# A change to a kernel

A Trainium2 kernel in raw Bass for eight cores. Each change is traced through the code before it is run; then its result is given, and at the end why.

## The inputs

From the reference program:

~~~python
kernel_name = 'mk_seq_postln_d2_jaxref_r8_3ec474'
~~~

The reference program's inputs, by name, type and shape, before any split over the cores:

~~~text
L0_attn_x: float32 [2, 1024, 128]
L0_attn_Wq: float32 [128, 128]
L0_attn_Wk: float32 [128, 128]
L0_attn_Wv: float32 [128, 128]
L0_attn_Wo: float32 [128, 128]
L0_attn_bo: float32 [128]
L0_ffn_q_w: float32 [128, 128]
L0_ffn_q_b: float32 [128]
L0_ffn_k_w: float32 [128, 64]
L0_ffn_k_b: float32 [64]
L0_ffn_v_w: float32 [128, 64]
L0_ffn_v_b: float32 [64]
L0_ffn_o_w: float32 [128, 128]
L0_ffn_o_b: float32 [128]
L0_ffn_router_w: float32 [128, 8]
L0_ffn_router_b: float32 [8]
L0_ffn_w1: float32 [8, 128, 256]
L0_ffn_b1: float32 [8, 256]
L0_ffn_w2: float32 [8, 256, 128]
L0_ffn_b2: float32 [8, 128]
L1_attn_Wq: float32 [16, 128, 64]
L1_attn_Wk: float32 [16, 128, 64]
L1_attn_Wv: float32 [16, 128, 64]
L1_attn_proj_w: float32 [128, 1024]
L1_attn_proj_b: float32 [128]
L1_ffn_gate_w: float32 [14, 128]
L1_ffn_w1: float32 [14, 128, 256]
L1_ffn_b1: float32 [14, 256]
L1_ffn_w2: float32 [14, 256, 128]
L1_ffn_b2: float32 [14, 128]
~~~

## The kernel

This version passes the check below. Parts that the changes do not touch are left out, as marked.

~~~python
from contextlib import ExitStack, contextmanager
import concourse.bass as bass
from concourse import mybir
F32 = mybir.dt.float32
F32R = mybir.dt.float32r
BF16 = mybir.dt.bfloat16
ALU = mybir.AluOpType
ACT = mybir.ActivationFunctionType
AX = mybir.AxisListType
P = 128
D = 128
B, S = 2, 1024
CORES = 8
SHARE = CORES // B
OWN = S // SHARE
OC = OWN // P
H = 16
BANK = 512
CB = BANK // P
CH = S // P
NB = S // BANK
G = 4
HG = H // G
HD = D // H
MROW = 0
# ... lines 26 to 29 left out
HS = 64
# ... lines 31 to 34 left out
class Phase:
    def __init__(self, nc, tag):
        self.nc, self.tag, self.buffers, self.semaphores = nc, tag, ExitStack(), []
    def sb(self, name, shape, dt=F32):
        return self.buffers.enter_context(self.nc.sbuf_tensor(f"{self.tag}_{name}", shape, dt))
    def sem(self, name):
        self.semaphores.append(self.nc.alloc_semaphore(name=f"{self.tag}_{name}"))
        return self.semaphores[-1]
    @contextmanager
    def block(self):
# ... lines 45 to 49 left out
class Banks:
    def __init__(self, ph, tensors):
        self.full = [ph.sem(f"bank{i}_full") for i in range(len(tensors))]
        self.free = [ph.sem(f"bank{i}_free") for i in range(len(tensors))]
        self.tensors = tensors
    def place(self, n):
        return n % len(self.tensors), n // len(self.tensors)
    def claim(self, pe, place):
        b, i = place
        if i:
            pe.wait_ge(self.free[b], i)
        return self.tensors[b]
    def filled(self, eng, place):
        b, i = place
        eng.wait_ge(self.full[b], i + 1)
        return self.tensors[b]
    def read(self, eng, place):
        b, i = place
        eng.wait_ge(self.free[b], i + 1)
class Kept:
    def __init__(self, nc, stack):
        def sb(name, shape, dt=F32):
            return stack.enter_context(nc.sbuf_tensor(name, shape, dt))
# ... lines 73 to 79 left out
        self.ident = sb("ident_sb", [P, P])
        self.identr = sb("identr", [P, P], F32R)
# ... lines 82 to 84 left out
        self.s_out = nc.alloc_semaphore(name="output_stored")
        self.s_ex1 = nc.alloc_semaphore(name="second_experts_loaded")
# ... lines 87 to 89 left out
    def keep_warm(self, pe, times, cols=BANK, bank=7):
        for _ in range(times):
# ... lines 92 to 94 left out
class HeadBuffers:
    def __init__(self, nc, stack, later):
        def sb(name, shape, dt=F32):
            return stack.enter_context(nc.sbuf_tensor(name, shape, dt))
        self.X = later.w1[:, 0:CB, :].rearrange("p e (c d) -> p (e c) d", d=D)
        self.XT = later.w1[:, CB:, :].rearrange("p e f -> p (e f)")
        self.qp = sb("qp", [P, G, S], F32R)
        self.hw = [sb(f"hw{i}", [P, 4, P]) for i in range(2)]
        self.hb = [sb(f"hb{i}", [P, 2]) for i in range(2)]
        self.vb = [sb(f"vb{i}", [P, D]) for i in range(2)]
        self.bo = sb("bo", [P, D])
        self.ob = sb("ob", [P, 1])
# ... lines 107 to 123 stand in the diff
    def place(self, ph):
        self.mf = ph.sb("mask", [P, P])
        self.s_id, self.s_w, self.s_m, self.s_pick, self.s_zero, self.s_clear, self.s_small = (ph.sem(x) for x in (
# ... lines 127 to 132 stand in the diff
        sp.dma_start(hb.X[:, 0:CB, :], xv[:, 0:CB, :]).then_inc(self.s_x[0], 16)
        sp.dma_start(K.ident[:], t["ident"]).then_inc(self.s_id, 16)
        sp.dma_start(hb.X[:, CB:, :], xv[:, CB:, :]).then_inc(self.s_x[1], 16)
# ... lines 136 to 150 stand in the diff
        pool.wait_ge(self.s_id, 16)
        pool.tensor_copy(K.identb[:], K.ident[:])
# ... lines 153 to 164 stand in the diff
    def tensor(self, pe):
        K, hb = self.K, self.hb
        pe.wait_ge(self.s_clear, 1)
        K.keep_warm(pe, 7, BANK - P)
        pe.wait_ge(self.s_id, 16)
        for n in range(NB):
            pe.wait_ge(self.s_x[n], 16)
            for c in range(CB):
                last = pe.transpose(K.bank(6 + n)[:, P * c:P * c + P], hb.X[:, CB * n + c, :], K.ident[:])
            last.then_inc(self.s_t, 1)
        pe.wait_ge(self.s_w, 48)
def project_phase(nc, K, hb, tag, layer, queries, load=None):
    ph = Phase(nc, tag)
    banks = Banks(ph, [K.bank(i) for i in range(6)])
    s_hi = ph.sem("hi_made")
    nq = queries.shape[1]
    width = min(BANK, nq)
    units = [(0, BANK * n, BANK) for n in range(NB)] + [(1, a, width) for a in range(0, nq, width)] + \
            [(2, BANK * n, BANK) for n in range(NB)]
    if load:
        load.place(ph)
        units.sort(key=lambda u: u[1])
# ... lines 187 to 195 stand in the diff
                load.tensor(pe)
            for n, (kind, a, cols) in enumerate(units):
                w = banks.claim(pe, banks.place(n))
                if load:
                    pe.wait_ge(load.s_xt, a // BANK + 1)
                if kind < 2:
                    last = pe.matmul(w[:, 0:cols], weights[:, kind, :], (queries if kind else hb.XT)[:, a:a + cols],
                                     start=True, stop=True)
                else:
                    for c in range(CB):
                        last = pe.matmul(w[:, P * c:P * c + P], hb.XT[:, a + P * c:a + P * c + P],
                                         weights[:, kind, :], start=True, stop=True)
                last.then_inc(banks.full[n % 6], 1)
        @block.scalar
        def _(act):
            if load:
                act.wait_ge(load.s_clear, 1)
                act.activation(K.table[:, 0:1], K.maskq[:, 0:1], ACT.Identity)
                act.wait_ge(load.s_w, 48)
            for n, (kind, a, cols) in enumerate(units):
                if kind < 2:
                    w = banks.filled(act, banks.place(n))
                    act.activation(hb.hi[kind][:, a:a + cols], w[:, 0:cols], ACT.Identity,
                                   bias=bias[:, kind:kind + 1]).then_inc(s_hi, 1)
        @block.vector
        def _(dve):
            if load:
                load.vector(dve)
                dve.wait_ge(load.s_w, 48)
                dve.wait_ge(load.s_zero, 1)
            for n, (kind, a, cols) in enumerate(units):
                w = banks.filled(dve, banks.place(n))
                if kind < 2:
                    dve.wait_ge(s_hi, rounded[n])
                    last = dve.scalar_tensor_tensor(hb.lo[kind][:, a:a + cols], w[:, 0:cols], bias[:, kind:kind + 1],
                                                    hb.hi[kind][:, a:a + cols].bitcast(F32), ALU.add, ALU.subtract)
                else:
                    c = a // P
                    last = dve.tensor_tensor(
                        hb.v[:, c:c + CB].rearrange("p c g (j r) -> p c (g j) r", r=32)[:, :, :, 0:HD],
                        w.rearrange("p (c h r) -> p c h r", c=CB, r=HD),
                        vb[:].rearrange("p (h r) -> p h r", r=HD).unsqueeze(1).broadcast_to([P, CB, H, HD]), ALU.add)
                last.then_inc(banks.free[n % 6], 1)
class Job:
    def __init__(self, g, q0, qw, causal):
        self.g, self.q0, self.qw, self.causal = g, q0, qw, causal
        self.chunks = range((q0 + qw) // P if causal else CH)
        self.halves = range(2 if self.chunks[-1] >= CB else 1)
# ... lines 244 to 251 left out
    def at(self, c, i):
        w = self.width(c)
        return slice(i * w, i * w + w)
    def ends_diagonal(self, i):
        c, j, heads = self.tiles[i]
        return self.causal and P * c >= self.q0 and j + heads == HG
    def keys(self, c, x):
        return min(BANK, self.q0 + P * c + P - BANK * x) if self.causal else BANK
# ... lines 260 to 266 stand in the diff
        total = sum((HG + HG) * job.width(c) for c in job.chunks)
        for c in job.chunks:
            for i, (chunk, _, heads) in enumerate(job.tiles):
                if chunk == c:
                    timed.append((n + done / total, ("score", n, i)))
                    done += heads * job.width(c)
            lagging.append(("weigh", n, c))
            if len(lagging) > LAG:
                timed.append((n + done / total, lagging.pop(0)))
                done += HG * job.width(c)
                if n and c == LAG - 1:
                    timed.append((n + done / total, ("out", n - 1, 0)))
    timed += [(last + 1.1, weigh) for weigh in lagging] + [(last + 1.5, ("out", last, 0))]
    for n, job in enumerate(jobs):
# ... lines 281 to 306 stand in the diff
    inv = [ph.sb(f"inv{i}", [P, widest]) for i in range(2)]
    ct = [ph.sb(f"ct{i}", [P, widest]) for i in range(2)]
    dn = ph.sb("dn", [P, 2, 16])
    rd = ph.sb("rd", [P, 16])
    inverses = [ph.sb(f"inverses{i}", [P, CB * HG]) for i in range(2)]
    rh = ph.sb("rh", [P, 2, 16], F32R)
    banks = Banks(ph, [K.bank(i) for i in range(WORK)])
    tiles = [K.bank(WORK + i) for i in range(TILES)]
    o_ps = K.bank(WORK + TILES)
    s_step = ph.sem("vector_step")
    s_mx = ph.sem("half_maxima")
    s_st, s_p, s_pv, s_oe = (ph.sem(x) for x in ("scores", "exp_done", "weighed", "outputs_read"))
    s_dn, s_rd, s_rr, s_ct = (ph.sem(x) for x in (
        "denominators_spread", "reciprocals", "reciprocals_back", "context"))
    s_ctc = [ph.sem(f"context_packed{i}") for i in range(2)]
    s_ahead = ph.sem("ahead")
    steps, last = attention_steps(jobs, late), len(jobs) - 1
# ... lines 324 to 350 stand in the diff
                    sp.dma_start(dn[:, n % 2, 0:qw // 32],
                                 oe[n % OUTPUTS][ONE::32, 0:qw].rearrange("j (a f) -> j a f", a=32)).then_inc(s_dn, 16)
                if kind == "reciprocal":
                    qw = jobs[n].qw
                    sp.wait_ge(s_rd, n + 1)
                    if n:
                        banks.read(sp, work["inverse", n - 1, 0])
                    for part in range(2):
                        sp.dma_start(rr[ONE + part::32, 0:qw].bitcast(F32).rearrange("j (a f) -> j a f", a=32),
                                     rh[:, part, 0:qw // 32].bitcast(F32)).then_inc(s_rr, 16)
                if kind == "out" and n == 0:
                    for dst, src in ahead:
                        sp.dma_start(dst, src).then_inc(s_ahead, 16)
                if kind == "inverse":
                    job = jobs[n]
                    sp.wait_ge(s_ct, n + 1)
                    for j in range(HG):
                        sp.dma_start(hb.ctc[HD * (HG * job.g + j):HD * (HG * job.g + j + 1), job.q0:job.q0 + job.qw],
                                     ct[n % 2][32 * j:32 * j + HD, 0:job.qw]).then_inc(s_ctc[n % 2], 16)
            for i in range(2):
                sp.wait_ge(s_ctc[i], 16 * HG * len(jobs[i:last - late + 1:2]))
            if ahead:
                sp.wait_ge(s_ahead, 16 * len(ahead))
        @block.gpsimd
# ... lines 375 to 382 stand in the diff
                    c = jobs[n].tiles[i][0]
                    x = pr[chunk_no[n, c] % RING][:, :, jobs[n].first(c):jobs[n].first(c) + P]
                    pool.wait_ge(s_p, chunk_tiles[n, c])
                    pool.affine_select(x, x, [[0, HG], [1, P]], ALU.is_ge, zero, base=0,
                                       channel_multiplier=-1).then_inc(s_sel, 1)
                if kind == "inverse":
                    job = jobs[n]
                    banks.read(pool, work[s])
                    if n >= 2:
                        pool.wait_ge(s_ctc[n % 2], 16 * HG * (n // 2))
                    pool.tensor_tensor(ct[n % 2][:, 0:job.qw], oe[n % OUTPUTS][:, 0:job.qw], inv[n % 2][:, 0:job.qw],
                                       ALU.mult).then_inc(s_ct, 1)
        @block.scalar
        def _(act):
# ... lines 397 to 418 stand in the diff
                if kind == "score":
                    job = jobs[n]
                    c, j, heads = job.tiles[i]
                    at, a, w = tile_no[n, i], job.first(c), job.width(c)
                    act.wait_ge(s_st, at + 1)
                    if chunk_no[n, c] >= RING:
                        act.wait_ge(s_pv, chunk_no[n, c] - RING + 1)
                    act.activation(pr[chunk_no[n, c] % RING][:, j:j + heads, a:a + w],
                                   tiles[at % TILES][:, 0:heads * w].rearrange("p (j q) -> p j q", q=w),
                                   ACT.Exp, scale=scale).then_inc(s_p, 1)
                if kind == "out":
                    act.wait_ge(s_pv, chunk_no[n, jobs[n].chunks[-1]] + 1)
                    if n >= OUTPUTS:
                        act.wait_ge(s_ct, n - OUTPUTS + 1)
                    act.activation(oe[n % OUTPUTS][:, 0:jobs[n].qw], o_ps[:, 0:jobs[n].qw], ACT.Copy).then_inc(s_oe, 1)
                if kind == "pack":
                    job, w = jobs[n], banks.filled(act, work[s])
                    r = slice(32 * job.g, 32 * job.g + 32)
                    act.activation(hb.ctc[r, job.q0:job.q0 + job.qw], w[r, 0:job.qw], ACT.Copy)\
                       .then_inc(banks.free[work[s][0]], 1)
                if kind == "inverse":
                    w = banks.filled(act, work[s])
                    if n >= 2:
                        act.wait_ge(s_ct, n - 1)
                    act.activation(inv[n % 2][:, 0:jobs[n].qw], w[:, 0:jobs[n].qw], ACT.Copy)\
                       .then_inc(banks.free[work[s][0]], 1)
        @block.vector
# ... lines 446 to 458 stand in the diff
                if kind == "spread":
                    w, qw = banks.filled(dve, work[s]), jobs[n].qw
                    if n - 2 > last - late:
                        banks.filled(dve, work["pack", n - 2, 0])
                    elif n >= 2:
                        dve.wait_ge(s_ctc[n % 2], 16 * HG * (n // 2))
                    dve.tensor_tensor(ct[n % 2][:, 0:qw], oe[n % OUTPUTS][:, 0:qw], w[:, 0:qw], ALU.mult)\
                       .then_inc(banks.free[work[s][0]], 1)
                if kind == "max":
                    job = jobs[n]
                    c, x, j, heads = job.maxima[i]
                    w, keys = banks.filled(dve, work[s]), job.keys(c, x)
                    mz = hb.mz[:, n % 2]
                    if n >= 2 and i == 0:
                        banks.filled(dve, work["top", n - 2, 0])
                    dst = mx[:, n % 2, c, x, j:j + heads] if len(job.halves) == 2 else \
# ... lines 475 to 483 left out
                    last_read.then_inc(banks.free[work[s][0]], 1)
                    if len(job.halves) == 2 and i == len(job.maxima) - 1:
                        for unit in range(max(0, i - WORK + 1), i + 1):
                            banks.read(dve, work["max", n, unit])
                        dve.tensor_tensor(mz[:, 0:job.qw // P, MROW::32], mx[:, n % 2, 0:job.qw // P, 0, :],
                                          mx[:, n % 2, 0:job.qw // P, 1, :], ALU.min).then_inc(s_mx, 1)
# ... lines 490 to 497 left out
                    dve.wait_ge(s_step, 2 * n + 2)
                    dve.tensor_tensor(rh[:, 1, 0:f], rd[:, 0:f], rh[:, 0, 0:f].bitcast(F32), ALU.subtract)\
                       .then_inc(s_rd, 1)
        @block.tensor
        def _(pe):
# ... lines 503 to 529 stand in the diff
                    c, x, j, heads = job.maxima[i]
                    w, keys = banks.claim(pe, work[s]), job.keys(c, x)
# ... lines 532 to 540 stand in the diff
                                         kpad[:, job.g, j + h, BANK * x:BANK * x + keys], start=True, stop=True)
                    last.then_inc(banks.full[work[s][0]], 1)
                if kind == "score":
                    job = jobs[n]
                    c, j, heads = job.tiles[i]
                    at, a, w = tile_no[n, i], job.first(c), job.width(c)
                    if i == 0:
                        banks.read(pe, work["top", n, 0])
                    if at >= TILES:
                        pe.wait_ge(s_p, at - TILES + 1)
# ... lines 551 to 554 left out
                if kind == "weigh":
                    job, c = jobs[n], i
                    a = job.first(c)
                    if (n, c) in selected:
                        pe.wait_ge(s_sel, selected[n, c] + 1)
# ... lines 560 to 568 left out
                if kind == "sums":
                    w = banks.claim(pe, work[s])
                    pe.wait_ge(s_oe, n + 1)
                    for c in range(jobs[n].qw // P):
                        last_pass = pe.matmul(w[:, HG * c:HG * c + HG], oe[n % OUTPUTS][:, P * c:P * c + P], hb.sums[:],
                                              start=True, stop=True)
                    last_pass.then_inc(banks.full[work[s][0]], 1)
                if kind == "spread":
                    w = banks.claim(pe, work[s])
                    banks.read(pe, work["sums", n, 0])
                    for c in range(jobs[n].qw // P):
                        for j in range(HG):
                            each = inverses[n % 2][:, HG * c + j:HG * c + j + 1].broadcast_to([P, 32])
                            last_pass = pe.matmul(w[32 * j:32 * j + 32, P * c:P * c + P], each, K.ident[:],
                                                  start=True, stop=True)
                    last_pass.then_inc(banks.full[work[s][0]], 1)
                if kind == "pack":
                    w, g, qw = banks.claim(pe, work[s]), jobs[n].g, jobs[n].qw
                    banks.read(pe, work["spread", n, 0])
                    pe.matmul(w[32 * g:32 * g + 32, 0:qw], hb.pack[:], ct[n % 2][:, 0:qw], start=True,
                              stop=True).then_inc(banks.full[work[s][0]], 1)
                if kind == "inverse":
                    w = banks.claim(pe, work[s])
                    pe.wait_ge(s_rr, 32 * (n + 1))
                    pe.matmul(w[:, 0:jobs[n].qw], hb.sel[:], rr[:, 0:jobs[n].qw], start=True,
                              stop=True).then_inc(banks.full[work[s][0]], 1)
WARM = 14
def norm_phase(nc, K, tag, X, XT, add, hb=None, out=None, split=False, router=None):
    ph = Phase(nc, tag)
# ... lines 598 to 600 left out
    cols = P * cb
    bias = hb.bo[:] if add == "context" else K.pb[:]
# ... lines 603 to 609 left out
    banks = Banks(ph, [K.bank(0), K.bank(1)])
# ... lines 611 to 615 left out
    with ph.block() as block:
        @block.sync
        def _(sp):
            if out is not None:
                ov = out.rearrange("(c p) d -> p c d", p=P)
                for n in range(nb):
                    sp.wait_ge(s_x, n + 1)
                    sp.dma_start(ov[:, cb * n:cb * n + cb, :], X[:, cb * n:cb * n + cb, :]).then_inc(K.s_out, 16)
                sp.wait_ge(K.s_out, 16 * nb)
        @block.gpsimd
        def _(pool):
            for n in range(nb):
                xs = X[:, cb * n:cb * n + cb, :]
                other = xs if add == "moe" else K.acc[:] if add == "clip" else bias.unsqueeze(1).broadcast_to([P, cb, D])
                pool.tensor_tensor(z[:, n], xs, other, ALU.add).then_inc(s_z, 1)
        @block.scalar
        def _(act):
# ... lines 633 to 645 left out
            for n in range(nb):
# ... lines 647 to 649 left out
                for c in range(cb):
                    last = act.activation(X[:, cb * n + c, :], z[:, n, c, :], ACT.Identity,
                                          bias=shift[:, n % 2, c:c + 1], scale=rs[:, n % 2, c:c + 1])
# ... lines 653 to 660 left out
        def _(dve):
            steps = [0]
# ... lines 663 to 709 left out
        def _(pe):
# ... lines 711 to 739 left out
def route_phase(nc, K, hb, tag, rw):
    ph = Phase(nc, tag)
# ... lines 742 to 744 left out
    with ph.block() as block:
        @block.tensor
        def _(pe):
            pe.matmul(w, hb.hw[1][:, 3, :], hb.ctc[:, 0:OWN], start=True, stop=True).then_inc(s_y, 1)
            pe.wait_ge(s_mt, 1)
            for c in range(OC):
                pe.matmul(K.bank(6)[:, P * c:P * c + rw.shape[1]], mt[:, P * c:P * c + P], rw[:], start=True, stop=True)
        @block.scalar
        def _(act):
            act.wait_ge(s_y, 1)
            act.activation(mt[:], w, ACT.Identity, bias=hb.ob[:]).then_inc(s_mt, 1)
            act.activation(K.xh[:], w, ACT.Identity, bias=hb.ob[:]).then_inc(s_xh, 1)
        @block.vector
        def _(dve):
            dve.wait_ge(s_mt, 1)
            dve.wait_ge(s_xh, 1)
            dve.tensor_tensor(K.xl[:], mt[:], K.xh[:].bitcast(F32), ALU.subtract)
class Experts:
    def __init__(self, nc, stack, tag, experts):
        def sb(name, shape, dt=F32):
            return stack.enter_context(nc.sbuf_tensor(f"{tag}_{name}", shape, dt))
# ... lines 766 to 778 left out
def experts_phase(nc, K, ex, tag, weights, floor, plus, ahead=(), later=(), split=False):
    ph = Phase(nc, tag)
# ... lines 781 to 796 left out
    s_ahead = ph.sem("ahead")
# ... lines 798 to 800 left out
    with ph.block() as block:
        @block.sync
        def _(sp):
            for dst, src in ahead:
                sp.dma_start(dst, src).then_inc(s_ahead, 16)
            for dst, src in later:
                sp.dma_start(dst, src).then_inc(K.s_ex1, 16)
            if ahead:
                sp.wait_ge(s_ahead, 16 * len(ahead))
        @block.gpsimd
        def _(pool):
            pool.memset(comb[:], 0.0).then_inc(s_comb, 1)
            for e in range(0 if split else E):
                pool.wait_ge(s_wh, e + 1)
                pool.tensor_tensor(ex.w1l[:, e, :], ex.w1[:, e, :], ex.w1h[:, e, :].bitcast(F32),
                                   ALU.subtract).then_inc(s_ws, 1)
        @block.scalar
        def _(act):
            for e in range(0 if split else E):
                act.activation(ex.w1h[:, e, :], ex.w1[:, e, :], ACT.Copy).then_inc(s_wh, 1)
            K.load_table(act, ACT.Exp)
            act.wait_ge(s_e, 1)
            act.activation(pb[:], lg[:], ACT.Exp).then_inc(s_s, 1)
            K.load_table(act, ACT.Gelu, 1)
            for e in range(E):
                w = up_banks.filled(act, up_banks.place(e))
                if e >= 2:
                    act.wait_ge(s_dn, e - 1)
                for f in range(FC):
                    last = act.activation(hid[e % 2][:, f, :], w[:, OWN * f:OWN * f + OWN], ACT.Gelu,
                                          bias=ex.b1[:, e, f:f + 1])
                    if f < FC - 1:
                        last.then_inc(s_g, 1)
                last.then_inc(up_banks.free[e % 3], 1)
                if e == 1:
                    act.wait_ge(s_ct, 1)
                    act.activation(combt[:], K.bank(7)[:, 0:OWN].rearrange("p (c t) -> p c t", c=OC),
                                   ACT.Copy).then_inc(s_ctr, 1)
# ... lines 839 to 915 left out
class RowWeights:
    def __init__(self, nc, stack):
        def sb(name, shape):
            return stack.enter_context(nc.sbuf_tensor(name, shape, F32))
# ... lines 920 to 930 left out
def row_steps():
    timed, lagging = [], []
# ... lines 933 to 956 left out
def rows_phase(nc, K, rw, tag, scale, spare, ex, loaded):
    ph = Phase(nc, tag)
# ... lines 959 to 964 left out
    ones = ph.sb("ones", [P, HS])
    mx = ph.sb("mx", [P, 2, CB, 2])
    mz = ph.sb("mz", [P, 2, CH, P], F32R)
    ri = ph.sb("ri", [P, BANK])
    on = [ph.sb(f"on{n}", [P, BANK]) for n in range(NP)]
    vd = [nc.dram_tensor(f"{tag}_values{i}", [P * H, HS], F32).ap() for i in range(OC)]
    banks = Banks(ph, [K.bank(i) for i in range(ROW_WORK)])
# ... lines 972 to 974 left out
    s_rnd, s_qd, s_kb = ph.sem("rounded"), ph.sem("queries_hi_twice"), ph.sem("keys_hi_twice")
    s_vd, s_v, s_mx = ph.sem("values_in_dram"), ph.sem("values_in_rows"), ph.sem("half_maxima")
    s_sel, s_wh = ph.sem("masked"), ph.sem("w1_rounded")
    s_st, s_p, s_pv, s_add, s_on = (ph.sem(x) for x in ("scores", "exp_done", "weighed", "added", "normalized"))
    steps = row_steps()
    work = {s: banks.place(n) for n, s in enumerate(s for s in steps if s[0] in ROW_WORK_STEPS)}
    TILES, UNITS = len(ROW_TILES), len(ROW_MAXIMA)
# ... lines 982 to 984 left out
    with ph.block() as block:
        @block.sync
        def _(sp):
            for kind, n, i in steps:
                if kind == "project" and i == 1:
                    sp.wait_ge(s_rnd, 8 * n + 4)
                    sp.dma_start(qa[n][HS:P, :].bitcast(F32), qa[n][0:HS, :].bitcast(F32)).then_inc(s_qd, 16)
                if kind == "project" and i == 3:
                    sp.wait_ge(s_rnd, 8 * n + 8)
                    sp.dma_start(kb[n][0:HS, :].bitcast(F32), ka[n][0:HS, :].bitcast(F32)).then_inc(s_kb, 16)
                if kind == "project" and i == 5:
                    for h in range(2):
                        banks.read(sp, work["project", n, 4 + h])
                    sp.dma_start(vd[n].rearrange("(x i) k -> x (i k)", i=H), vs[:]).then_inc(s_vd, 16)
                    sp.wait_ge(s_vd, 16 * (n + 1))
                    sp.dma_start(v[n], vd[n].rearrange("(c p) k -> p c k", p=P)).then_inc(s_v, 16)
        @block.gpsimd
        def _(pool):
            pool.memset(mz[:].bitcast(F32), 0.0).then_inc(s_const, 1)
            pool.memset(ones[:], 1.0).then_inc(s_const, 1)
            pool.wait_ge(s_const, 2)
            for i in range(OC):
                pool.memset(kb[i][HS:HS + 1, :].bitcast(F32), 1.0).then_inc(s_one, 1)
            pool.wait_ge(s_one, OC)
            zero, e = pool.to_reg(0.0), 0
            for n in range(NP):
                for c in range(CH):
                    x = (pr[c] if c else ps[n % 2])[:, 0:P]
                    pool.wait_ge(s_p, TILES * n + chunk_tiles[c])
                    pool.affine_select(x, x, [[1, P]], ALU.is_ge, zero, base=0, channel_multiplier=-1).then_inc(s_sel, 1)
                    if n and c < CH - 2 and e < ex.n:
                        if e == 0:
                            pool.wait_ge(K.s_ex1, loaded)
                        pool.tensor_copy(ex.w1h[:, e, :], ex.w1[:, e, :]).then_inc(s_wh, 1)
                        pool.wait_ge(s_wh, e + 1)
                        pool.tensor_tensor(ex.w1l[:, e, :], ex.w1[:, e, :], ex.w1h[:, e, :].bitcast(F32), ALU.subtract)
                        e += 1
        @block.scalar
        def _(act):
            K.load_table(act, ACT.Exp)
            for s in steps:
# ... lines 1026 to 1043 left out
                if kind == "score":
                    c, x = ROW_TILES[i]
                    a, b = row_tile(c, x)
                    at = TILES * n + i
# ... lines 1048 to 1053 left out
                    dst = pr[c][:, a - P * c:b - P * c] if c else ps[n % 2][:, a:b]
                    act.activation(dst, tiles[at % ROW_SCORES][:, 0:b - a], ACT.Exp, scale=scale).then_inc(s_p, 1)
        @block.vector
        def _(dve):
            dve.wait_ge(s_const, 2)
            for s in steps:
                kind, n, i = s
                if kind == "project" and ROW_PROJECTIONS[i][0] != "v":
                    what, h = ROW_PROJECTIONS[i]
                    w = banks.filled(dve, work[s])
                    hi, lo, rows = (ka, ka, slice(HS, P)) if what == "k" else (qa, qb, slice(0, HS))
# ... lines 1065 to 1070 left out
                if kind == "max":
# ... lines 1072 to 1075 left out
                    w, cols = banks.filled(dve, work[s]), min(BANK, P * (c + 1) - BANK * x)
                    dst = mx[:, n % 2, c - CB, x:x + 1] if c >= CB else mz[:, n % 2, c, HS:HS + 1]
# ... lines 1078 to 1109 left out
        def _(pe):
            for s in steps:
# ... lines 1112 to 1123 left out
                if kind == "max":
                    c, x = ROW_MAXIMA[i]
                    w, cols = banks.claim(pe, work[s]), min(BANK, P * (c + 1) - BANK * x)
# ... lines 1127 to 1145 left out
                if kind == "score":
                    c, x = ROW_TILES[i]
                    a, b = row_tile(c, x)
                    at, pair, s0 = TILES * n + i, n // 2, S * (n % 2)
# ... lines 1150 to 1153 left out
                    if at >= ROW_SCORES:
                        pe.wait_ge(s_p, at - ROW_SCORES + 1)
# ... lines 1156 to 1160 left out
                if kind == "weigh":
                    pe.wait_ge(s_sel, CH * n + i + 1)
# ... lines 1163 to 1172 left out
                if kind == "denominators":
# ... lines 1174 to 1181 left out
                    last.then_inc(banks.full[work[s][0]], 1)
                if kind == "out":
# ... lines 1184 to 1191 left out
                    last.then_inc(banks.full[work[s][0]], 1)
def build(nc, t):
    with ExitStack() as stack:
        K = Kept(nc, stack)
        ex0 = Experts(nc, stack, "ex0", E0)
        layer0 = ExitStack()
        hb = HeadBuffers(nc, layer0, ex0)
        project_phase(nc, K, hb, "project0", 0, hb.XT, Load(K, hb, t))
        small = [(hb.hw[1][:], t["hw1"]), (hb.hb[1][:], t["hb1"]), (hb.vb[1][:], t["vb1"].partition_broadcast(P)),
                 (hb.bo[:], t["bo0"].partition_broadcast(P)), (hb.ob[:], t["ob1"]), (hb.own[:], t["own"]),
# ... lines 1202 to 1212 stand in the diff
        with ExitStack() as layer1:
            ex1 = Experts(nc, layer1, "ex1", E1)
            rw = RowWeights(nc, layer1)
            second = ex1.loads(t, 1)
            ex1.split_buffers(nc, layer1)
            with ExitStack() as moe0:
                ex0.split_buffers(nc, moe0)
                experts_phase(nc, K, ex0, "moe0", K.router[0], 0.0, 1e-8, later=second,
                              ahead=[(rw.wq[:], t["wq2"]), (rw.wk[:], t["wk2"]),
# ... lines 1222 to 1227 left out
CAUSAL_ORDER = [(0, BANK, 0)] + [(BANK, BANK, g) for g in range(G)] + [(0, BANK, g) for g in range(1, G)]
def kernel(**inputs):
# ... lines 1230 to 1234 left out
    def head_columns(w, stride, hd):
        out = np.zeros(w.shape[:-1] + (H, HD), f32)
        out[..., :hd] = w.reshape(w.shape[:-1] + (H, stride))[..., :hd]
        return out.reshape(w.shape[:-1] + (H * HD,))
    def head_weights(wk, bk, wq, bq, wv, bv, wo, hd):
        return (np.stack([head_columns(wk, hd, hd), head_columns(wq, HD, hd), head_columns(wv, hd, hd),
                          head_columns(wo.T, hd, hd).T], axis=1),
                np.stack([head_columns(bk, hd, hd), head_columns(bq, HD, hd)], axis=1), head_columns(bv, hd, hd))
# ... lines 1243 to 1257 stand in the diff
                                 a["L0_ffn_v_b"], a["L0_ffn_o_w"][:lat], HD // 2)
    wq, wk, wv = (a[f"L1_attn_W{x}"].transpose(1, 0, 2) for x in "qkv")
# ... lines 1260 to 1268 stand in the diff
        "hw0": hw0, "hb0": hb0, "vb0": vb0, "bo0": a["L0_attn_bo"],
        "hw1": hw1, "hb1": hb1, "vb1": vb1, "ob1": a["L0_ffn_o_b"].reshape(D, 1),
        "rw0": a["L0_ffn_router_w"],
        "rb0": a["L0_ffn_router_b"],
        "rank0": np.tile(np.arange(E0, 0, -1, dtype=f32), (P, 1)),
        "wq2": wq.reshape(D, H * HS),
# ... lines 1275 to 1280 left out
        "rank1": np.tile(np.arange(E1, 0, -1, dtype=f32), (P, 1)),
    }
    for n, layer in enumerate(("L0_ffn", "L1_ffn")):
# ... lines 1284 to 1302 left out
~~~

## The check

Each version is built for the chip and then run in the instruction-level simulator with its race detector on. The run must end, and the outputs must be finite and agree with the reference within bounds. A version can fail by a data race, a semaphore race, a deadlock, NaN or inf, wrong values, a read of memory that it has not written, or a refusal by the build. The simulator fills memory that was never written with NaN and refuses most reads of bytes that still belong to an earlier tile.

## Change 1, to the kernel above

~~~diff
--- before.py
+++ after.py
@@ -107,17 +107,34 @@
         self.own = sb("own_sb", [P, SHARE])
         self.sums = sb("sums_sb", [P, HG])
         self.pack = sb("pack_sb", [P, 32])
-        self.rows = sb("rows_sb", [P, HG])
-        self.onerow = sb("onerow_sb", [P, HG + 1])
         self.hi = [sb(f"{x}hi", [P, S], F32R) for x in "kq"]
         self.lo = [sb(f"{x}lo", [P, S], F32R) for x in "kq"]
-        self.pick = sb("pick", [P, 4, G, P], F32R)
+        self.s_strip = [[[nc.alloc_semaphore(name=f"strips{layer}_{g}_{x}") for x in range(NB)] for g in range(G)]
+                        for layer in range(2)]
         self.kpad = sb("kpad", [P, G, HG, S], F32R)
         self.v = sb("v", [P, CH, G, P])
         self.mz = sb("mz", [P, 2, CB, P], F32R)
         self.rr = sb("rr", [P, BANK], F32R)
         self.sel = sb("sel_sb", [P, P], F32R)
         self.ctc = sb("ctc", [P, S])
+def copy_strips(sp, hb, layer, g, x, nq):
+    a = slice(BANK * x, BANK * x + BANK)
+    for j in range(HG):
+        head = slice(HD * (HG * g + j), HD * (HG * g + j) + HD)
+        for n, src in enumerate((hb.hi[0], hb.lo[0], hb.hi[0])):
+            r = 32 * j + HD * (n + 1)
+            sp.dma_start(hb.kpad[r:r + HD, g, j, a].bitcast(F32), src[head, a].bitcast(F32))\
+              .then_inc(hb.s_strip[layer][g][x], 16)
+    if BANK * x < nq:
+        a = slice(BANK * x, min(BANK * x + BANK, nq))
+        for j in range(HG):
+            head = slice(HD * (HG * g + j), HD * (HG * g + j) + HD)
+            for n, src in enumerate((hb.hi[1], hb.hi[1], hb.lo[1])):
+                r = 32 * j + HD * (n + 1)
+                sp.dma_start(hb.qp[r:r + HD, g, a].bitcast(F32), src[head, a].bitcast(F32))\
+                  .then_inc(hb.s_strip[layer][g][x], 16)
+def strips_copied(x, nq):
+    return 16 * (6 if BANK * x < nq else 3) * HG
 class Load:
     def __init__(self, K, hb, t):
         self.K, self.hb, self.t = K, hb, t
@@ -127,6 +144,7 @@
             "identity", "weights", "masks", "rounded_constants", "zeros", "mask_cleared", "constants"))
         self.s_x = [ph.sem(f"x{n}") for n in range(NB)]
         self.s_t, self.s_xt = ph.sem("transposed"), ph.sem("transposes_out")
+        self.s_planes, self.s_queries = ph.sem("first_planes_cleared"), ph.sem("queries_cleared")
     def sync(self, sp):
         K, hb, t = self.K, self.hb, self.t
         xv = t["x"].rearrange("(c p) d -> p c d", p=P)
@@ -136,15 +154,18 @@
         for dst, src in [(hb.hw[0][:], t["hw0"]), (hb.hb[0][:], t["hb0"]), (hb.vb[0][:], t["vb0"].partition_broadcast(P))]:
             sp.dma_start(dst, src).then_inc(self.s_w, 16)
         sp.dma_start(self.mf[:], t["mask"]).then_inc(self.s_m, 16)
-        small = [(hb.onerow[:], t["onerow"]), (hb.rows[:], t["rows"]), (hb.sums[:], t["sums"]), (hb.pack[:], t["pack"])]
-        for dst, src in small:
+        for dst, src in [(hb.sums[:], t["sums"]), (hb.pack[:], t["pack"])]:
             sp.dma_start(dst, src).then_inc(self.s_small, 16)
-        sp.wait_ge(self.s_small, 16 * len(small))
     def gpsimd(self, pool):
+        pool.memset(self.hb.qp[:].bitcast(F32), 0.0).then_inc(self.s_queries, 1)
         pool.memset(self.hb.v[:], 0.0).then_inc(self.s_zero, 1)
         pool.wait_ge(self.s_zero, 1)
         pool.memset(self.hb.v[:].rearrange("p c g (j r) -> p (c g j) r", r=32)[:, :, ONE:ONE + 1], 1.0)
-        t, rounded = self.t, [(self.hb.pick, "pick"), (self.K.identr, "ident"), (self.hb.sel, "sel")]
+        t, rounded = self.t, [(self.K.identr, "ident"), (self.hb.sel, "sel")]
+        pool.wait_ge(self.s_planes, 1)
+        for j in range(HG):
+            r = slice(32 * j + MROW, 32 * j + MROW + 1)
+            pool.dma_start(self.hb.kpad[r, 0, j, :], t["ones"]).then_inc(self.s_pick, 16)
         for dst, name in rounded:
             pool.dma_start(dst[:], t[name]).then_inc(self.s_pick, 16)
         K, hb = self.K, self.hb
@@ -153,12 +174,13 @@
         pool.wait_ge(self.s_m, 16)
         pool.wait_ge(self.s_clear, 1)
         pool.tensor_copy(K.maskq[:, BANK - P:], self.mf[:])
-        pool.wait_ge(self.s_pick, 16 * len(rounded))
+        pool.wait_ge(self.s_pick, 16 * (len(rounded) + HG))
     def vector(self, dve):
         K, hb = self.K, self.hb
         dve.memset(K.maskq[:], 0.0).then_inc(self.s_clear, 1)
         dve.memset(hb.mz[:].bitcast(F32), 0.0)
         dve.memset(hb.rr[:].bitcast(F32), 0.0)
+        dve.memset(hb.kpad[:, 0].bitcast(F32), 0.0).then_inc(self.s_planes, 1)
         for n in range(NB):
             dve.wait_ge(self.s_t, n + 1)
             dve.tensor_copy(hb.XT[:, BANK * n:BANK * n + BANK], K.bank(6 + n)).then_inc(self.s_xt, 1)
@@ -187,9 +209,26 @@
     weights, bias, vb = hb.hw[layer], hb.hb[layer], hb.vb[layer]
     rounded = [sum(kind < 2 for kind, _, _ in units[:n + 1]) for n in range(len(units))]
     with ph.block() as block:
-        if load:
-            block.sync(load.sync)
-            block.gpsimd(load.gpsimd)
+        @block.sync
+        def _(sp):
+            if load:
+                load.sync(sp)
+                sp.wait_ge(load.s_queries, 1)
+                sp.wait_ge(load.s_planes, 1)
+            for x in range(NB):
+                for n, (kind, a, cols) in enumerate(units):
+                    if kind < 2 and a == BANK * x:
+                        banks.read(sp, banks.place(n))
+                copy_strips(sp, hb, layer, 0, x, nq)
+            if load:
+                sp.wait_ge(load.s_small, 32)
+        @block.gpsimd
+        def _(pool):
+            if load:
+                load.gpsimd(pool)
+            else:
+                for j in range(HG):
+                    pool.memset(hb.qp[32 * j + MROW:32 * j + MROW + 1, :, 0:nq].bitcast(F32), 0.0)
         @block.tensor
         def _(pe):
             if load:
@@ -260,7 +299,7 @@
     def diagonal(self, c, x):
         return self.causal and BANK * x + self.keys(c, x) == self.q0 + P * c + P
 def attention_steps(jobs, late):
-    timed, made, last = [], set(), len(jobs) - 1
+    timed, last = [], len(jobs) - 1
     lagging = []
     for n in range(last + 1):
         job, done = jobs[n], 0
@@ -281,26 +320,20 @@
         count = len(job.maxima)
         timed += [(n - 1 + MAX_FROM + (MAX_TO - MAX_FROM) * (i + 0.5) / count, ("max", n, i)) for i in range(count)]
         timed.append((n - 1 + TOP_AT, ("top", n, 0)))
-        for x in job.halves:
-            if (job.g, x) not in made:
-                made.add((job.g, x))
-                timed.append((n - 2 + KEYS_AT + 0.1 * x, ("keys", job.g, x)))
-        timed.append((n - 2 + KEYS_AT + 0.25, ("queries", n, 0)))
         if n <= last - late:
             timed += [(n + 2 + RECIPROCAL_AT, ("reciprocal", n, 0)), (n + INVERSE_AT, ("inverse", n, 0))]
         else:
             timed += [(n + at, (kind, n, 0)) for kind, at in (("sums", 1.6), ("spread", 1.7), ("pack", 1.8))]
     return [s for _, s in sorted(timed, key=lambda x: x[0])]
-MAX_FROM, MAX_TO, TOP_AT, KEYS_AT, RECIPROCAL_AT, INVERSE_AT = -0.3, 0.7, 0.8, 0.0, 0.1, 2.6
+MAX_FROM, MAX_TO, TOP_AT, RECIPROCAL_AT, INVERSE_AT = -0.3, 0.7, 0.8, 0.1, 2.6
 LAG = 2
-WORK_STEPS = ("max", "top", "keys", "queries", "inverse", "sums", "spread", "pack")
+WORK_STEPS = ("max", "top", "inverse", "sums", "spread", "pack")
 WORK, TILES = 4, 3
 RING, OUTPUTS = 3, 4
-def attention_phase(nc, K, hb, tag, jobs, scale, late, ahead=(), clear=False):
+def attention_phase(nc, K, hb, tag, layer, jobs, scale, late, ahead=(), clear=False):
     ph = Phase(nc, tag)
     kpad, qp, v, rr = hb.kpad, hb.qp, hb.v, hb.rr
     widest = max(job.qw for job in jobs)
-    kc = [ph.sb(f"kc{i}", [P, BANK], F32R) for i in range(2)]
     pr = [ph.sb(f"pr{i}", [P, HG, widest]) for i in range(RING)]
     mx = ph.sb("mx", [P, 2, CB, 2, HG])
     oe = [ph.sb(f"oe{i}", [P, widest]) for i in range(OUTPUTS)]
@@ -324,27 +357,25 @@
     work = {s: banks.place(n) for n, s in enumerate(s for s in steps if s[0] in WORK_STEPS)}
     tile_no = {s[1:]: n for n, s in enumerate(s for s in steps if s[0] == "score")}
     chunk_no = {s[1:]: n for n, s in enumerate(s for s in steps if s[0] == "weigh")}
-    keys_no = {s[1:]: n for n, s in enumerate(s for s in steps if s[0] == "keys")}
-    s_kd = [ph.sem(f"keys_padded{i}") for i in range(len(keys_no))]
-    DIRECT = len(jobs[0].halves)
+    nq = max(job.q0 + job.qw for job in jobs)
     selected = {(s[1], jobs[s[1]].tiles[s[2]][0]): at for at, s in enumerate(
         s for s in steps if s[0] == "score" and jobs[s[1]].ends_diagonal(s[2]))}
-    s_sel, s_clear = ph.sem("masked"), ph.sem("planes_cleared")
+    s_sel, s_clear, s_ones = ph.sem("masked"), ph.sem("planes_cleared"), ph.sem("ones_rows")
     chunk_tiles = {}
     for (n, i), at in tile_no.items():
         chunk_tiles[n, jobs[n].tiles[i][0]] = at + 1
     with ph.block() as block:
         @block.sync
         def _(sp):
+            for g in range(1, G):
+                if clear:
+                    sp.wait_ge(s_clear, g)
+                    for j in range(HG):
+                        r = slice(32 * j + MROW, 32 * j + MROW + 1)
+                        sp.dma_start(kpad[r, g, j, :].bitcast(F32), kpad[r, 0, j, :].bitcast(F32)).then_inc(s_ones, 16)
+                for x in range(NB):
+                    copy_strips(sp, hb, layer, g, x, nq)
             for kind, n, i in steps:
-                if kind == "keys" and keys_no[n, i] >= DIRECT:
-                    at, a = keys_no[n, i], slice(BANK * i, BANK * i + BANK)
-                    banks.read(sp, work[kind, n, i])
-                    if clear:
-                        sp.wait_ge(s_clear, at - DIRECT + 1)
-                    for j in range(HG):
-                        r = slice(32 * j, 32 * j + 32)
-                        sp.dma_start(kpad[r, n, j, a].bitcast(F32), kc[at % 2][r, :].bitcast(F32)).then_inc(s_kd[at], 16)
                 if kind == "out" and n <= last - late:
                     qw = jobs[n].qw
                     sp.wait_ge(s_oe, n + 1)
@@ -375,8 +406,8 @@
         def _(pool):
             zero = pool.to_reg(0.0)
             if clear:
-                for g, x in [k for k in keys_no if keys_no[k] >= DIRECT]:
-                    pool.memset(kpad[:, g, :, BANK * x:BANK * x + BANK].bitcast(F32), 0.0).then_inc(s_clear, 1)
+                for g in range(1, G):
+                    pool.memset(kpad[:, g].bitcast(F32), 0.0).then_inc(s_clear, 1)
             for s in steps:
                 kind, n, i = s
                 if kind == "score" and jobs[n].ends_diagonal(i):
@@ -397,22 +428,7 @@
             K.load_table(act, ACT.Exp)
             for s in steps:
                 kind, n, i = s
-                if kind == "keys":
-                    at = keys_no[n, i]
-                    if at == 0:
-                        w = banks.filled(act, work[s])
-                        for j in range(HG):
-                            act.activation(kpad[:, n, j, BANK * i:BANK * i + BANK], w, ACT.Identity,
-                                           bias=hb.onerow[:, j:j + 1], scale=hb.rows[:, j:j + 1]).then_inc(s_kd[at], 1)
-                        act.wait_ge(s_kd[at], HG)
-                        act.sem_inc(banks.free[work[s][0]], 1)
-                    elif at >= DIRECT:
-                        w = banks.filled(act, work[s])
-                        if at >= DIRECT + 2:
-                            act.wait_ge(s_kd[at - 2], 16 * HG)
-                        act.activation(kc[at % 2][:], w, ACT.Identity,
-                                       bias=hb.onerow[:, HG:]).then_inc(banks.free[work[s][0]], 1)
-                if kind in ("queries", "top"):
+                if kind == "top":
                     job, w = jobs[n], banks.filled(act, work[s])
                     act.activation(qp[:, job.g, job.q0:job.q0 + job.qw], w[:, 0:job.qw], ACT.Copy)\
                        .then_inc(banks.free[work[s][0]], 1)
@@ -446,13 +462,6 @@
         def _(dve):
             for s in steps:
                 kind, n, i = s
-                if kind == "keys" and 0 < keys_no[n, i] < DIRECT:
-                    w, at = banks.filled(dve, work[s]), keys_no[n, i]
-                    for j in range(HG):
-                        dve.tensor_scalar(kpad[:, n, j, BANK * i:BANK * i + BANK], w, hb.rows[:, j:j + 1],
-                                          hb.onerow[:, j:j + 1], ALU.mult, ALU.add).then_inc(s_kd[at], 1)
-                    dve.wait_ge(s_kd[at], HG)
-                    dve.sem_inc(banks.free[work[s][0]], 1)
                 if kind == "sums":
                     w, cols = banks.filled(dve, work[s]), HG * (jobs[n].qw // P)
                     dve.reciprocal(inverses[n % 2][:, 0:cols], w[:, 0:cols]).then_inc(banks.free[work[s][0]], 1)
@@ -503,27 +512,18 @@
             pairs = 0
             for s in steps:
                 kind, n, i = s
-                if kind == "keys":
-                    w = banks.claim(pe, work[s])
-                    pe.matmul(w, hb.pick[:, 0, n], hb.hi[0][:, BANK * i:BANK * i + BANK], start=True, stop=False)
-                    pe.matmul(w, hb.pick[:, 1, n], hb.lo[0][:, BANK * i:BANK * i + BANK], start=False,
-                              stop=True).then_inc(banks.full[work[s][0]], 1)
-                if kind in ("queries", "top"):
+                if kind == "top":
                     job, w = jobs[n], banks.claim(pe, work[s])
-                    a = slice(job.q0, job.q0 + job.qw)
-                    if kind == "top" and len(job.halves) == 2:
+                    if len(job.halves) == 2:
                         pairs += 1
                         pe.wait_ge(s_mx, pairs)
-                    elif kind == "top":
+                    else:
                         for unit in range(max(0, len(job.maxima) - WORK), len(job.maxima)):
                             banks.read(pe, work["max", n, unit])
-                    pe.matmul(w[:, 0:job.qw], hb.pick[:, 2, job.g], hb.hi[1][:, a], start=True, stop=False)
-                    last_pass = pe.matmul(w[:, 0:job.qw], hb.pick[:, 3, job.g], hb.lo[1][:, a], start=False,
-                                          stop=kind == "queries")
-                    if kind == "top":
-                        for c in range(job.qw // P):
-                            last_pass = pe.matmul(w[:, P * c:P * c + P], hb.mz[:, n % 2, c, :], K.identr[:], start=False,
-                                                  stop=c == job.qw // P - 1)
+                    pe.matmul(w[:, 0:job.qw], K.identr[:], qp[:, job.g, job.q0:job.q0 + job.qw], start=True, stop=False)
+                    for c in range(job.qw // P):
+                        last_pass = pe.matmul(w[:, P * c:P * c + P], hb.mz[:, n % 2, c, :], K.identr[:], start=False,
+                                              stop=c == job.qw // P - 1)
                     last_pass.then_inc(banks.full[work[s][0]], 1)
                 if kind == "max":
                     job = jobs[n]
@@ -532,9 +532,10 @@
                     if n + i == 0:
                         K.keep_warm(pe, 14 if clear else 5)
                     if i == 0:
-                        banks.read(pe, work["queries", n, 0])
-                        for y in job.halves:
-                            pe.wait_ge(s_kd[keys_no[job.g, y]], HG if keys_no[job.g, y] < DIRECT else 16 * HG)
+                        for y in sorted({job.q0 // BANK, *job.halves}):
+                            pe.wait_ge(hb.s_strip[layer][job.g][y], strips_copied(y, nq))
+                        if clear and job.g:
+                            pe.wait_ge(s_ones, 16 * HG * job.g)
                     for h in range(heads):
                         q = job.q0 + P * c
                         last = pe.matmul(w[:, keys * h:keys * h + keys], qp[:, job.g, q:q + P],
@@ -1202,11 +1203,11 @@
                  (K.pb[:], t["pb2"].partition_broadcast(P))]
         for i, (w, b, rank) in enumerate(K.router):
             small += [(w[:], t[f"rw{i}"]), (b[:], t[f"rb{i}"].partition_broadcast(P)), (rank[:], t[f"rank{i}"])]
-        attention_phase(nc, K, hb, "attn0", [Job(g, q0, qw, True) for q0, qw, g in CAUSAL_ORDER], HD ** -0.5, 3, small,
+        attention_phase(nc, K, hb, "attn0", 0, [Job(g, q0, qw, True) for q0, qw, g in CAUSAL_ORDER], HD ** -0.5, 3, small,
                         clear=True)
         norm_phase(nc, K, "norm0", hb.X, hb.XT, "context", hb=hb)
         project_phase(nc, K, hb, "project1", 1, K.xto[:])
-        attention_phase(nc, K, hb, "attn1", [Job(g, 0, OWN, False) for g in range(G)], (HD // 2) ** -0.5, 2,
+        attention_phase(nc, K, hb, "attn1", 1, [Job(g, 0, OWN, False) for g in range(G)], (HD // 2) ** -0.5, 2,
                         ex0.loads(t, 0))
         route_phase(nc, K, hb, "route0", K.router[0][0])
         layer0.close()
@@ -1243,15 +1244,6 @@
     zero = np.zeros(D, f32)
     rows = np.arange(P)
     later = rows[:, None] < rows[None, :]
-    pick = np.zeros((P, 4, G, P), f32)
-    for g in range(G):
-        for j in range(HG):
-            for r in range(HD):
-                src, dst = HD * (HG * g + j) + r, 32 * j + r
-                pick[src, 0, g, [dst + HD, dst + 3 * HD]] = 1.0
-                pick[src, 1, g, dst + 2 * HD] = 1.0
-                pick[src, 2, g, [dst + HD, dst + 2 * HD]] = 1.0
-                pick[src, 3, g, dst + 3 * HD] = 1.0
     hw0, hb0, vb0 = head_weights(a["L0_attn_Wk"], zero, a["L0_attn_Wq"], zero, a["L0_attn_Wv"], zero, a["L0_attn_Wo"], HD)
     lat = D // 2
     hw1, hb1, vb1 = head_weights(a["L0_ffn_k_w"], a["L0_ffn_k_b"], a["L0_ffn_q_w"], a["L0_ffn_q_b"], a["L0_ffn_v_w"],
@@ -1260,9 +1252,7 @@
     arrays = {
         "ident": np.eye(P, dtype=f32),
         "mask": np.where(later, f32(-BIG), f32(0.0)),
-        "rows": (rows[:, None] // 32 == np.arange(HG)).astype(f32),
-        "onerow": np.stack([rows == 32 * j + MROW for j in range(HG)] + [rows % 32 == MROW], axis=1).astype(f32),
-        "pick": pick,
+        "ones": np.ones((1, S), f32),
         "sel": ((rows[:, None] // 32 == rows[None, :] // 32) & (rows[:, None] % 32 // 2 == ONE // 2)).astype(f32),
         "sums": ((rows[:, None] // 32 == np.arange(HG)) & (rows[:, None] % 32 == ONE)).astype(f32),
         "pack": ((rows[:, None] // 32 == np.arange(32) // HD) & (rows[:, None] % 32 == np.arange(32) % HD)).astype(f32),
~~~

### Trace

1. The diff, in order:
   - HeadBuffers drops `rows`, `onerow` and `pick`, and adds 16 persistent semaphores `s_strip[layer][g][x]`.
   - `copy_strips` DMAs 8-row strips of `hi`/`lo` into `kpad` and `qp`. `strips_copied` gives the count to wait for.
   - Load gains `s_planes` and `s_queries`, a Pool memset of `qp`, a DVE memset of `kpad[:, 0]`, and four "ones" DMAs on `s_pick`. `s_small` falls to two DMAs.
   - project_phase's sync block copies group 0. Its Pool block clears the MROW rows of `qp` when there is no load.
   - Attention loses the "keys" and "queries" steps, `kc`, `s_kd` and DIRECT. It gains `s_ones`, and SP copies groups 1 to 3.
   - Pool clears `kpad[:, g]` for g = 1..3 with `s_clear`.
   - "top" now multiplies `identr` by `qp`. "max" waits on `s_strip` and `s_ones`.
   - The host drops `pick`, `rows` and `onerow`, and adds `ones` of shape (1, 1024).

2. Strip geometry. With HD = 8 and HG = 4, `r = 32 * j + HD * (n + 1)` gives rows 8, 16 and 24 for j = 0, and 104, 112 and 120 for j = 3. The source head runs from 0..8 (g=0, j=0) to 120..128 (g=3, j=3). Keys carry hi, lo, hi and queries carry hi, hi, lo, so the products are hi·hi, lo·hi and hi·lo. The removed `pick` sent key lo to `dst + 2 * HD` and query lo to `dst + 3 * HD`, the same layout. Rows 32j..32j+7 are not touched, so MROW = 0 stays apart. Source and destination are both in SBUF and the bitcasts keep one dtype, so no cast is asked of the SP queue.

3. Counts. In layer 0, nq = 1024: each x gets 12 key and 12 query DMAs, or 384, and `strips_copied` returns 16·6·4 = 384. In layer 1, nq = 256: x = 0 gives 384, and at x = 1 the test 512 < 256 fails, giving 192. Attention's nq is max(q0+qw), which is 1024 and then 256, agreeing with `queries.shape[1]`. Each of these semaphores is waited on only at its full total, so no partial sum can satisfy it.

4. Does group 0 read `hi`/`lo` too early? In layer 0 the sorted units are (0,0), (1,0), (2,0), (0,512), (1,512), (2,512), one bank each. `banks.read(sp, ...)` waits for free ≥ 1, which DVE raises after writing `lo`, and DVE has already waited `s_hi` for ACT's write. Layer 1 units are (0,0), (0,512), (1,0), (2,0), (2,512): x = 0 waits units 0 and 2, and x = 1 waits unit 1. Both sources are therefore complete before the copies.

5. First writes of `kpad` and `qp` in layer 0. SP waits `s_queries` and `s_planes` before its strips. Pool waits `s_planes` before the ones DMAs into single rows 0, 32, 64 and 96 of plane 0. Those rows are disjoint from the strips. `s_pick` now receives 2 + 4 DMAs and its wait is 96. Pool's casts from float32 to float32r use SWDGE, where the Trainium skill's DMA page allows a cast. DVE's memset depends on nothing from Pool, so no cycle arises.

6. Stale rows in layer 1. After attention 0, rows 32j of `qp` hold maxima. The new Pool memset clears those rows over 0:256 for all g in project1, and the strips overwrite rows 8..31. `kpad` keeps its ones rows. Rows 1..7 remain zero, because "top" adds the zero rows of `mz`. Values come out as intended.

7. The "top" step reads `qp` on PE and ACT then writes the same columns. ACT waits for bank full, raised by the last matmul, and MATMULs complete in program order, so the earlier "max" reads are done too. "score" waits `banks.read(pe, work["top", n, 0])`. For Job(g, 512, 512) the halves 0 and 1 are awaited, which also covers the query strip for x = 1. Job(g, 0, 512) needs x = 0 only. This part is ordered.

8. Space shrinks: `pick` was 8 KiB and the two `kc` buffers 4 KiB per partition. No sum is needed.

9. Clearing groups 1 to 3 in attention 0. Pool increments `s_clear` per group and SP waits `s_clear` ≥ g before writing plane g. Pool's three memsets target separate planes, in sequence. The strips and the ones rows thus follow the clear of their own plane.

10. Who guarantees that the ones rows have landed? SP runs, for g = 1: four DMAs with `.then_inc(s_ones, 16)`, then 48 strips. It then waits `s_clear` ≥ 2, issues four more ones DMAs on the same `s_ones`, and so on. Totals are 64, 128 and 192. PE waits `pe.wait_ge(s_ones, 16 * HG * job.g)`: 64 for g = 1, 128 for g = 2, 192 for g = 3.

11. Can the 64 be met by something other than group 1's four DMAs? Nothing on SP waits for group 1's ones to finish before group 2's are issued; the only gate is Pool's memset of another plane. Suppose three DMAs of group 1 are complete (48) and one of group 2 adds 16: the count is 64 while one ones row of plane 1 is still in flight. The Trainium skill's DMA page says completion is not FIFO per issuing engine, and that two DMAs in flight sharing one semaphore can satisfy the earlier wait through the later DMA's increments.

12. Does the strip wait just before it close the gap? `hb.s_strip[layer][1][y]` shows that the later strip DMAs landed, but issue order on SP is not completion order, so it says nothing of the earlier ones DMA. The wait of 128 for g = 2 is open to group 3's increments in the same way. Only 192 is a full total. PE's first g = 1 job is n = 2, with no feedback from PE to SP before the group 2 and 3 DMAs are issued.

13. The surrounding code avoids this pattern: `s_x` has one semaphore per load, `s_ctc` is split by parity, and the removed `s_kd` had one per key step. The shared `s_ones` has intermediate waits with later increments free to arrive.

14. Weighing. Steps 2 to 9 close. The waits of 64 and 128 on `s_ones` can be met by different increments on every schedule, whatever the simulated timing. The consequence would be a read of an unlanded ones row in `kpad`, but the ambiguous wait is what a race detector meets first. The forecast is a semaphore race, with the remaining doubt being whether the detector treats one queue's DMAs as ordered.

Verdict before the run: it fails with a semaphore race (chance of passing: 14 in 100).

### Result

The version failed with a semaphore race.

~~~text
SemaphoreRace: PE (I-1634) waits for semaphore $141 attn0_ones_rows >= 64, which can be met by SP (I-249) (incremented it to 16), SP (I-250) (incremented it to 32), SP (I-251) (incremented it to 48), SP (I-252) (incremented it to 64) and also by SP (I-252) (incremented it to 64), SP (I-302) (incremented it to 80), SP (I-303) (incremented it to 96), SP (I-304) (incremented it to 112): on hardware the wait may pass after either.
~~~

## Why change 1 failed

Another version passed the same check. Against the failing version:

~~~diff
--- before.py
+++ after.py
@@ -360,7 +360,7 @@
     nq = max(job.q0 + job.qw for job in jobs)
     selected = {(s[1], jobs[s[1]].tiles[s[2]][0]): at for at, s in enumerate(
         s for s in steps if s[0] == "score" and jobs[s[1]].ends_diagonal(s[2]))}
-    s_sel, s_clear, s_ones = ph.sem("masked"), ph.sem("planes_cleared"), ph.sem("ones_rows")
+    s_sel, s_clear = ph.sem("masked"), ph.sem("planes_cleared")
     chunk_tiles = {}
     for (n, i), at in tile_no.items():
         chunk_tiles[n, jobs[n].tiles[i][0]] = at + 1
@@ -372,7 +372,7 @@
                     sp.wait_ge(s_clear, g)
                     for j in range(HG):
                         r = slice(32 * j + MROW, 32 * j + MROW + 1)
-                        sp.dma_start(kpad[r, g, j, :].bitcast(F32), kpad[r, 0, j, :].bitcast(F32)).then_inc(s_ones, 16)
+                        sp.dma_start(kpad[r, g, j, :].bitcast(F32), kpad[r, 0, j, :].bitcast(F32)).then_inc(hb.s_strip[layer][g][0], 16)
                 for x in range(NB):
                     copy_strips(sp, hb, layer, g, x, nq)
             for kind, n, i in steps:
@@ -533,9 +533,8 @@
                         K.keep_warm(pe, 14 if clear else 5)
                     if i == 0:
                         for y in sorted({job.q0 // BANK, *job.halves}):
-                            pe.wait_ge(hb.s_strip[layer][job.g][y], strips_copied(y, nq))
-                        if clear and job.g:
-                            pe.wait_ge(s_ones, 16 * HG * job.g)
+                            ones = 16 * HG if clear and job.g and not y else 0
+                            pe.wait_ge(hb.s_strip[layer][job.g][y], strips_copied(y, nq) + ones)
                     for h in range(heads):
                         q = job.q0 + P * c
                         last = pe.matmul(w[:, keys * h:keys * h + keys], qp[:, job.g, q:q + P],
~~~

In attention 0, SP issues four ones-row DMAs for each g = 1, 2, 3, all with `.then_inc(s_ones, 16)`, while PE waits `16 * HG * job.g`: 64, 128, 192. SP's only gate between groups is `sp.wait_ge(s_clear, g)`, a Pool memset of another plane. It never waits for group 1's rows before issuing group 2's.

The message gives two ways to reach 64: I-249 to I-252, or I-252 with I-302, I-303 and I-304. The second leaves three group 1 rows unaccounted for. The rule comes from the message and the DMA page: an intermediate total shared by DMAs in flight does not say which have landed. The wait for 128 has the same fault; only 192 is a complete total.

The repair deletes `s_ones`, increments `hb.s_strip[layer][g][0]` instead, and waits `strips_copied(y, nq) + ones`, 384 + 64 = 448 for y = 0 of groups 1 to 3. That is everything this semaphore ever receives, and every job waits on y = 0, so the fault is cured rather than hidden.

A chip may be harmed: the page reports stale reads from this pattern. The neighbouring strip wait may help only partly, since eight-row strips use at most eight engines by the page's rule, while a 1024-element row may use sixteen. How this row is split is not printed; chip not run.

The trace in hindsight. The forecast was right, and by the real cause. Steps 10 and 11 decided it: totals 64, 128 and 192, and the mix of 48 from group 1 with 16 from group 2. The message prints another mix, one from group 1 and three from group 2, under the same rule.

Step 12 is false in "says nothing of the earlier ones DMA". By the DMA page an increment lands after every earlier write of its own engine, so a finished eight-row strip covers the ones-row writes on its engines, at most eight; the other engines stay uncovered.

The result settles step 14's doubt: the checker does not take one queue's DMAs to complete in issue order. The ambiguous 128 wait that step 12 named is absent from the passing version.

To carry over. When DMA groups issued without waiting for each other or for the consumer's wait share one semaphore, check whether any consumer waits for less than the total that all of them can add. When two DMAs are issued on one HWDGE queue (here SP's) and the issuer does not wait for the earlier one in between, a wait on the later DMA's own semaphore covers the earlier one's writes only on the engines that the later DMA uses.
